# A change to a kernel

A Trainium2 kernel in Tile for eight cores. Each change is traced through the code before it is run; then its result is given, and at the end why.

## The inputs

From the reference program:

~~~python
kernel_name = 'mk_macaron_d1_jaxref_r2_1cf9a4'
~~~

The reference program's inputs, by name, type and shape, before any split over the cores:

~~~text
L0_attn_x: bfloat16 [4, 2048, 512]
L0_attn_ln_w: bfloat16 [512]
L0_attn_ln_b: bfloat16 [512]
L0_attn_W_in: bfloat16 [2048, 512]
L0_attn_W_conv: bfloat16 [1024, 4]
L0_attn_b_conv: bfloat16 [1024]
L0_attn_W_xproj: bfloat16 [64, 1024]
L0_attn_W_dt: bfloat16 [1024, 32]
L0_attn_b_dt: bfloat16 [1024]
L0_attn_A_log: bfloat16 [1024, 16]
L0_attn_D_skip: bfloat16 [1024]
L0_attn_W_out: bfloat16 [512, 1024]
L0_ffn_W_r: bfloat16 [512, 512]
L0_ffn_W_k: bfloat16 [512, 512]
L0_ffn_W_v: bfloat16 [512, 512]
L0_ffn_mu_r: bfloat16 [512]
L0_ffn_mu_k: bfloat16 [512]
~~~

## The kernel

This version passes the check below. Parts that the changes do not touch are left out, as marked.

~~~python
import numpy as np
import concourse.bass as bass
from concourse import mybir
from concourse.libnrt import (
    PhysicalAddress,
    get_dma_mask_from_physical,
    logical_to_physical_core_id,
)
BF = mybir.dt.bfloat16
F32 = mybir.dt.float32
ALU = mybir.AluOpType
ACT = mybir.ActivationFunctionType
POOL = mybir.EngineType.Pool
SP = mybir.EngineType.SP
P = 128
L = 2048
D = 512
TS = [512, 512, 512, 512]
NCH = len(TS)
OFF = [sum(TS[:c]) for c in range(NCH)]
TM = max(TS)
HM = TM // 2
N = 16
EPS = 1e-5
GRP = 4
NG = N // GRP
def input_shard_spec():
    b = ("core_a", "core_b")
    return {
        "L0_attn_x": (b, None, None),
        "L0_attn_W_conv": ("hbm", None),
        "L0_attn_b_conv": ("hbm",),
        "L0_attn_W_xproj": (None, "hbm"),
        "L0_attn_W_dt": ("hbm", None),
        "L0_attn_b_dt": ("hbm",),
        "L0_attn_A_log": ("hbm", None),
        "L0_attn_D_skip": ("hbm",),
    }
def _narrow(mask, n):
    out = 0
    for i in range(16):
        if mask >> i & 1 and n:
            out |= 1 << i
            n -= 1
    return out
def _phys(logical):
    return logical_to_physical_core_id(logical)
class Arm:
    def __init__(self, arm):
        self.arm = arm
        self.rank = arm.logical % 8
        self.base = arm.logical - self.rank
        self.h = self.rank % 2
        self.b = self.rank // 2
    def phys(self, rank):
        return PhysicalAddress.from_phys(_phys(self.base + rank), node_id=self.arm.node_id_4)
    def mask(self, src, dst, n):
        s, d = _phys(self.base + src), _phys(self.base + dst)
        if s == d:
            return _narrow(0xFFFF, n)
        return _narrow(get_dma_mask_from_physical(s, d), n)
    def dst(self, rank, n):
        pa = self.phys(rank)
        return dict(pid=pa.pnc, routing_id=pa.rid, dma_engine_mask=self.mask(self.rank, rank, n))
def kernel(tc, ins, outs):
    nc = tc.nc
    from contextlib import ExitStack
    with ExitStack() as st:
        K(tc, nc, ins, outs, st).run()
DG = (P + 1) * GRP
NE = 8
AHEAD_A = 5
AHEAD_X = 3
LAG = 6
class K:
    def __init__(self, tc, nc, ins, outs, st):
        self.tc, self.nc, self.ins, self.out, self.st = tc, nc, ins, outs[0], st
        self.x1r, self.fr, self.xts = {}, {}, {}
    def run(self):
        tc, nc, st = self.tc, self.nc, self.st
        self.W = st.enter_context(tc.tile_pool(name="w", bufs=1))
        self.S = st.enter_context(tc.tile_pool(name="s", bufs=2))
        self.PS = st.enter_context(tc.tile_pool(name="ps", bufs=2, space=bass.MemoryType.PSUM))
        self.DR = st.enter_context(tc.tile_pool(name="dr", bufs=2, space=bass.MemoryType.DRAM))
        W = self.W
        self.xn_all = [W.tile([P, 2, 4 * HM], BF, name=f"xn_all{c}") for c in range(2)]
        self.dbl_in = [W.tile([P, TM // P, 64], F32, name=f"dbl_in{c}") for c in range(3)]
        self.y_all = [W.tile([P, 2, 4 * HM], BF, name=f"y_all{c}") for c in range(2)]
        self.halo_in = [W.tile([P, 4], BF, name=f"halo_in{c}") for c in range(NCH + 1)]
        self.obuf = self.DR.tile([8, NCH, P, HM // P, D], BF, name="obuf", bufs=1)
        nc.gpsimd.memset(self.halo_in[0][:], 0.0)
        shared = [t[:] for t in self.xn_all + self.dbl_in + self.y_all + self.halo_in]
        shared.append(self.obuf[:])
        with tc.collective(replica_groups=[list(range(8))], shared_outs=shared, sems=5 * NCH + 2) as cc:
            self.cc = cc
            with tc.manual_schedule():
                self.body()
    def sem(self, kind, c):
        return self.cc.sems["xdyho".index(kind) * NCH + c]
    def late_sem(self, kind):
        return self.cc.sems[5 * NCH + "yo".index(kind)]
    def wk(self, shape, dtype, name="wk"):
        return self.PS.tile(shape, dtype, name=name, tag="wk", bufs=3)
    def setup(self):
        nc, W, S, ins = self.nc, self.W, self.S, self.ins
# ... lines 106 to 110 left out
        hx = S.tile([P, D], BF, name="hx", tag="th_b", bufs=2)
        nc.sync.dma_start(out=hx[0:1, :], in_=x[0][TS[0] // 2 - 1:TS[0] // 2, :])
        hy = S.tile([P, D], BF, name="hy", tag="u", bufs=2)
        def nat(src, shape, eng):
            t = S.tile(shape, BF, name="nat", tag="hh", bufs=4)
            eng.dma_start(out=t[:], in_=src)
            return t
        def sq(key):
            return ins[key][:].rearrange("(j p) c -> p j c", p=P)
        def raw(name, key, n, eng):
            t = W.tile([P, n], BF, name=name + "_b")
            eng.dma_start(out=t[:], in_=ins[key][:].rearrange("(k p) -> p k", p=P))
            return t
        muk_b = raw("muk", "L0_ffn_mu_k", 4, nc.scalar)
        mur_b = raw("mur", "L0_ffn_mu_r", 4, nc.scalar)
        natk = nat(sq("L0_ffn_W_k"), [P, 4, D], nc.scalar)
        natr = nat(sq("L0_ffn_W_r"), [P, 4, D], nc.sync)
        tab = np.zeros((8, P, 1), np.float32)
        for r in range(8):
            tab[r, :, 0] = r % 2
        tab = nc.inline_tensor(tab, name="half_masks")
        hm = W.tile([P, 1], F32, name="hm")
        nc.sync.dma_start(out=hm[:], in_=tab[bass.ds(pid, 1)].squeeze(0))
        natv = nat(sq("L0_ffn_W_v"), [P, 4, D], nc.sync)
        def src_in(z):
            return ins["L0_attn_W_in"][bass.ds(h * D + z * 2 * D, D), :].rearrange("(j p) c -> p j c", p=P)
        nat0 = nat(src_in(0), [P, 4, D], nc.sync)
        for c in range(1, NCH):
            nc.sync.dma_start(out=hy[c - 1:c, :], in_=x[0][bass.ds(h * (TS[c] // 2) + OFF[c] - 1, 1), :])
        ident32 = S.tile([P, P], F32, name="ident32", bufs=1, tag="x2")
# ... lines 141 to 143 left out
        self.ident = W.tile([P, P], BF, name="ident")
        nc.gpsimd.tensor_copy(self.ident[:], ident32[:])
        self.state = W.tile([P, 4, N], F32, name="state")
        nc.gpsimd.memset(self.state[:], 0.0)
        self.mhalf = W.tile([P, 2], F32, name="mhalf")
        nc.gpsimd.memset(self.mhalf[:], -0.5)
        self.junk = W.tile([P, 1], F32, name="junk")
        self.carry = W.tile([P, 4, 3], BF, name="carry")
        nc.gpsimd.memset(self.carry[:], 0.0)
        def f32(src, n, name):
            t = W.tile([P, n], F32, name=name)
            nc.vector.tensor_copy(t[:], src[:])
            return t
        def one_minus(src, name):
            t = W.tile([P, 4], F32, name=name)
            nc.vector.tensor_scalar(out=t[:], in0=src[:], scalar1=-1.0, scalar2=1.0, op0=ALU.mult, op1=ALU.add)
            return t
        muk = f32(muk_b, 4, "muk")
# ... lines 162 to 172 left out
        wcb = W.tile([P, 4, 4], BF, name="wcb")
        nc.gpsimd.dma_start(out=wcb[:], in_=ins["L0_attn_W_conv"][:].rearrange("(k p) j -> p k j", p=P))
        bconv_b = raw("bconv", "L0_attn_b_conv", 4, nc.gpsimd)
        natx = S.tile([P, D], BF, name="natx", tag="u", bufs=2)
        nc.gpsimd.dma_start(out=natx[0:64, :], in_=ins["L0_attn_W_xproj"][:])
        natd = W.tile([P, 4, 32], BF, name="natd")
        nc.gpsimd.dma_start(out=natd[:], in_=ins["L0_attn_W_dt"][:].rearrange("(k p) r -> p k r", p=P))
        alb = W.tile([P, 4, N], BF, name="alb")
# ... lines 181 to 196 left out
        def transpose_in(natt, emit):
            for k in range(4):
                ps = self.wk([P, 4 * P], BF)
                for j in range(4):
                    nc.tensor.transpose(out=ps[:, j * P:(j + 1) * P], in_=natt[:, j, k * P:(k + 1) * P],
                                        identity=self.ident[:])
                emit(k, ps)
        self.wrm, self.wrp, self.wkm, self.wkp, self.wv = (
            W.tile([P, 4, D], BF, name=n) for n in ("wrm", "wrp", "wkm", "wkp", "wv"))
        def two(dm, dp, m, m1):
            def emit(k, ps):
                evac(dm[:, k, :], ps[:], m[:, k:k + 1], "a")
                evac(dp[:, k, :], ps[:], m1[:, k:k + 1], "v")
            return emit
# ... lines 211 to 213 left out
        self.halo = W.tile([P, 4, NCH], BF, name="halo")
        def to_halo(xb, n, c):
            ps = self.wk([P, 4, 8], BF)
            for k in range(4):
                nc.tensor.transpose(out=ps[:, k, 0:n], in_=xb[:, k * P:(k + 1) * P], identity=self.ident[:n, :n])
            nc.vector.tensor_copy(self.halo[:, :, c:c + n], ps[:, :, 0:n])
# ... lines 220 to 222 left out
        self.xnT0 = S.tile([P, 4, HM + 1], BF, name="xnT", tag="xnT_f", bufs=1)
# ... lines 224 to 228 left out
        self.win = W.tile([P, 4, 2, D], BF, name="win")
        self.bin = W.tile([P, 2, 4], F32, name="bin")
        def rest():
# ... lines 232 to 244 left out
            self.A = W.tile([P, 4, N], F32, name="A")
# ... lines 246 to 250 left out
        def project(z, natt, lnw, wait=True):
            bps = self.PS.tile([P, 4], F32, name="bps", tag="yp", bufs=1)
            for k in range(4):
                ps = self.wk([P, 4 * P], BF)
                for j in range(4):
                    nc.tensor.transpose(out=ps[:, j * P:(j + 1) * P], in_=natt[:, j, k * P:(k + 1) * P],
                                        identity=self.ident[:])
                raw_t = S.tile([P, D], BF, name="raww", tag="th_b", bufs=2)
                nc.vector.tensor_copy(raw_t[:], ps[:])
                nc.scalar.activation(self.win[:, k, z, :], ps[:], ACT.Identity, scale=lnw[:, k:k + 1])
                def bias(k=k, raw_t=raw_t, bps=bps, z=z):
                    for j in range(4):
                        nc.tensor.matmul(bps[:, j:j + 1], raw_t[:, j * P:(j + 1) * P], lnb_b[:, k:k + 1],
                                         start=(k == 0 and j == 0), stop=(k == 3), skip_group_check=True)
                    if k == 3:
                        nc.vector.tensor_copy(self.bin[:, z, :], bps[:])
                if wait:
                    yield
                bias()
        def rest_of():
            wc = f32(wcb[:].rearrange("p k j -> p (k j)"), 16, "wc")
            self.bconv = f32(bconv_b, 4, "bconv")
            self.convd = W.tile([P, 4, 4, P], BF, name="convd")
            for k in range(4):
                for j in range(4):
                    nc.vector.tensor_scalar(out=self.convd[:, k, j, :], in0=self.ident[:],
                                            scalar1=wc[:, 4 * k + j:4 * k + j + 1],
                                            scalar2=1.0, op0=ALU.mult, op1=ALU.mult)
            self.wx = W.tile([P, 4, 64], BF, name="wx")
            ps = self.wk([P, 4, 64], BF)
            for k in range(4):
                nc.tensor.transpose(out=ps[:, k, :], in_=natx[0:64, k * P:(k + 1) * P], identity=self.ident[:64, :64])
            nc.vector.tensor_copy(self.wx[:], ps[:])
            self.wdt = W.tile([32, 4, P], BF, name="wdt")
            ps = self.wk([32, 4, P], BF)
            for k in range(4):
                nc.tensor.transpose(out=ps[:, k, :], in_=natd[:, k, :], identity=self.ident[:])
            nc.vector.tensor_copy(self.wdt[:], ps[:])
            self.warm(8)
            nc.vector.tensor_scalar(out=self.A[:], in0=self.A[:], scalar1=-1.0, scalar2=None, op0=ALU.mult)
            self.bdt = f32(bdt_b, 4, "bdt")
            dsk = f32(dsk_b, 4, "dsk")
            self.dskd = W.tile([P, 4, P], BF, name="dskd")
            for k in range(4):
                nc.vector.tensor_scalar(out=self.dskd[:, k, :], in0=self.ident[:], scalar1=dsk[:, k:k + 1],
                                        scalar2=1.0, op0=ALU.mult, op1=ALU.mult)
            yield
        self.sent = self.ffn_done = self.swapped = False
        return rest()
    def norm_rows(self, hy, to_halo):
        for xb in self.norm(hy[0:NCH - 1, :], "_b", NCH - 1, True):
            yield
        to_halo(xb, NCH - 1, 1)
    def preload(self, func):
        self.nc.scalar.activation(self.junk[:], self.mhalf[:, 0:1], func)
    def late(self):
        nc, W, S = self.nc, self.W, self.S
        self.wout = W.tile([P, 2, 4, D], BF, name="wout")
        ts = []
        for o in range(2):
            off = self.h * D if o == 0 else (1 - self.h) * D
            t = S.tile([P, 4, D], BF, name="nat", tag=("y", "x2")[o], bufs=1)
# ... lines 313 to 315 left out
        zero = S.tile([P, DG], BF, name="zero", tag="th_b", bufs=2)
        nc.gpsimd.memset(zero[:], 0.0)
        self.dz = [self.DR.tile([NG * TM // P, P * DG], BF, name=f"dz{i}", bufs=1) for i in range(2)]
# ... lines 319 to 323 left out
        for o in range(2):
            for k in range(4):
                ps = self.wk([P, D], BF)
                for j in range(4):
                    nc.tensor.transpose(out=ps[:, j * P:(j + 1) * P], in_=ts[o][:, j, k * P:(k + 1) * P],
                                        identity=self.ident[:])
                nc.scalar.copy(out=self.wout[:, o, k, :], in_=ps[:])
                yield
    def load_x(self, c):
        nc, H = self.nc, TS[c] // 2
        xt = self.S.tile([P, HM // P, D], BF, name="xt", tag="xt", bufs=1)
        src = self.ins["L0_attn_x"][0][bass.ds(self.h * H + OFF[c], H), :].rearrange("(i p) d -> p i d", p=P)
        nc.sync.dma_start(out=xt[:, 0:H // P, :], in_=src)
        self.xts[c] = xt
    def stats(self, a, who, p=P):
        nc = self.nc
        bs = self.S.tile([P, 6], F32, name="bs", tag="bs" + who, bufs=2)
        mv = self.S.tile([P, 2], F32, name="mv", tag="mv" + who, bufs=3)
        nc.vector.bn_stats(out=bs[:p, :], in_=a)
        nc.vector.bn_aggr(out=mv[:p, :], in_=bs[:p, :])
        return mv
    def norm(self, a, who, p=P, fast=False):
        nc = self.nc
        mv = self.stats(a, who, p)
        r = self.S.tile([P, 3], F32, name="rr", tag="rr" + who, bufs=2)
# ... lines 349 to 352 left out
        xb = self.S.tile([P, D], BF, name="xb", tag="xb" + who, bufs=2)
# ... lines 354 to 358 left out
            nc.vector.tensor_scalar(out=xb[:p, :], in0=a, scalar1=mv[:p, 0:1], scalar2=r[:p, 0:1],
                                    op0=ALU.subtract, op1=ALU.mult)
        else:
            nc.scalar.activation(xb[:p, :], a, ACT.Identity, scale=r[:p, 0:1], bias=r[:p, 2:3])
        yield xb[:p, :]
    def to_channels(self, src, i, dst):
        nc = self.nc
        ps = self.wk([P, 4, P], BF)
        for k in range(4):
            nc.tensor.transpose(out=ps[:, k, :], in_=src[:, k * P:(k + 1) * P], identity=self.ident[:])
        nc.scalar.copy(out=dst[:, :, i * P:(i + 1) * P], in_=ps[:])
    def ffn(self, xnT, H, fast, emit, who):
        nc, S = self.nc, self.S
        nb, mg = H // P, 512 // H
        ka = S.tile([P, 4, HM], BF, name="ka", tag="ka" + who, bufs=1)
        krs = []
        def square(m, kr):
            eng = nc.vector if fast else nc.gpsimd
            eng.tensor_tensor(out=ka[:, m:m + mg, :H], in0=kr, in1=kr, op=ALU.mult)
        for m2 in range(0, 4, mg):
            ps = self.wk([P, mg, H], F32)
            for mi in range(mg):
                m = m2 + mi
                for k in range(4):
                    nc.tensor.matmul(ps[:, mi, :], self.wkm[:, k, m * P:(m + 1) * P], xnT[:, k, 1:H + 1],
                                     start=(k == 0), stop=False)
                for k in range(4):
                    nc.tensor.matmul(ps[:, mi, :], self.wkp[:, k, m * P:(m + 1) * P], xnT[:, k, 0:H],
                                     start=False, stop=(k == 3))
                if mi % (mg // 2) == mg // 2 - 1 and mi < mg - 1:
                    yield "hold"
            kr = S.tile([P, mg * H], BF, name="kr", tag="kr" + who, bufs=1)
            kr = kr[:].rearrange("p (m t) -> p m t", m=mg)
            nc.scalar.activation(kr, ps[:], ACT.Relu)
            yield
            square(m2, kr)
        ths = []
        for i in range(nb):
            ps = self.wk([P, D], F32)
            for k in range(4):
                nc.tensor.matmul(ps[:], xnT[:, k, 1 + i * P:1 + (i + 1) * P], self.wrm[:, k, :],
                                 start=(k == 0), stop=False)
            yield "hold"
            for k in range(4):
                nc.tensor.matmul(ps[:], xnT[:, k, i * P:(i + 1) * P], self.wrp[:, k, :], start=False, stop=(k == 3))
            th = S.tile([P, D], BF, name="th", tag="th" + who, bufs=2)
            nc.scalar.activation(th[:], ps[:], ACT.Tanh, scale=0.5)
            ths.append(th)
            yield
        def block(i):
            ps = self.wk([P, D], F32)
            for k in range(4):
                nc.tensor.matmul(ps[:], ka[:, k, i * P:(i + 1) * P], self.wv[:, k, :], start=(k == 0), stop=(k == 3))
            yield "hold"
            if not fast:
                for _ in range(4):
                    yield "hold"
            g = S.tile([P, D], F32, name="g", tag="g" + who, bufs=2 if who == "_f" else 1)
            nc.vector.scalar_tensor_tensor(out=g[:], in0=ths[i][:], scalar=1.0, in1=ps[:], op0=ALU.add, op1=ALU.mult)
            yield
            yield from emit(i, g)
        self.ffn_done = True
        yield from self.stagger([block(i) for i in range(nb)], 1 if fast else 3)
    def stagger(self, gens, gap):
        live, step = [], 0
        while gens or live:
            if gens and step % gap == 0:
                live.append(gens.pop(0))
            said = []
            for g in list(live):
# ... lines 429 to 431 left out
                else:
                    said.append(w)
            if said or gens:
                yield "hold" if "hold" in said else None
            step += 1
    def front(self, c, fast=False):
        nc, S, tc, cc = self.nc, self.S, self.tc, self.cc
        T = TS[c]
        H, nb, nt = T // 2, T // 2 // P, T // P
        eng = nc.vector if fast else nc.gpsimd
        xt = self.xts[c]
        def start(i):
            norm = self.norm(xt[:, i, :], "_f")
            next(norm)
            yield
            next(norm)
            for _ in range(5):
                yield
            xb = next(norm)
            yield
            self.to_channels(xb, i, xnT[:, :, 1:])
            yield
        if c == 0:
            xnT = self.xnT0
        else:
            xnT = S.tile([P, 4, HM + 1], BF, name="xnT", tag="xnT_f", bufs=1)
            nc.scalar.copy(out=xnT[:, :, 0:1], in_=self.halo[:, :, c:c + 1])
            yield from self.stagger([start(i) for i in range(nb)], 1)
        x1r = S.tile([P, HM // P, D], BF, name="x1r", tag="x1r", bufs=3)
        self.x1r[c] = x1r
        xs_flat = S.tile([P, 4 * HM], BF, name="xs_own", tag="xs_own", bufs=1)[:, :4 * H]
        xs_own = xs_flat.rearrange("p (k t) -> p k t", k=4)
        def emit(i, g):
# ... lines 465 to 470 left out
            sc = S.tile([P, 8], F32, name="sc", tag="sc", bufs=2)
            xb = S.tile([P, D], BF, name="xb", tag="xb_f", bufs=2)
            ts, pool = eng.tensor_scalar, nc.gpsimd
            def power(o, i_):
                pool.tensor_tensor(out=sc[:, o:o + 1], in0=sc[:, i_:i_ + 1], in1=self.mhalf[:, 0:1], op=ALU.pow)
# ... lines 476 to 498 left out
            self.to_channels(xb, i, xs_own)
            nc.scalar.activation(x1r[:, i, :], g[:], ACT.Identity, scale=sc[:, 4:5], bias=sc[:, 5:6])
            yield
        yield from self.ffn(xnT, H, fast, emit, "_f")
        if c + 1 < NCH:
            self.load_x(c + 1)
        yield
        xf = self.xn_all[c % 2][:, :, :4 * H]
        xa = xf.rearrange("p f (k t) -> p f k t", k=4)
        for arm in tc.SwitchCoreId([POOL], n=128):
            a = Arm(arm)
# ... lines 510 to 512 left out
        if fast:
            self.preload(ACT.Silu)
            self.sent = True
        for _ in range(5):
            yield
        xs = S.tile([P, 4, TM + 3], BF, name="xs", tag="xs", bufs=1)
        xc, zs, de, uT = [], [], [], []
        nc.scalar.copy(out=xs[:, :, 0:3], in_=self.carry[:])
        for m in range(4):
            ps = self.wk([P, 2, H], F32)
            for k in range(4):
                nc.tensor.matmul(ps[:], self.win[:, k, 0, m * P:(m + 1) * P], xa[:, :, k, :],
                                 start=(k == 0), stop=(k == 3))
            nc.scalar.activation(xs[:, m, 3:3 + T].rearrange("p (f t) -> p f t", f=2), ps[:], ACT.Identity,
                                 bias=self.bin[:, 0, m:m + 1])
            yield
        nc.scalar.copy(out=self.carry[:], in_=xs[:, :, T:T + 3])
        def batch(mm, act):
            pss = []
            yield "want"
            for m in range(4):
# ... lines 534 to 536 left out
                ps = self.wk([P, T], F32)
                mm(m, ps)
                pss.append(ps)
                if m < 2:
                    yield "lock"
            for m in range(1, 4):
                act(m, pss[m])
            yield
        def conv(m, ps):
            for j in range(4):
                nc.tensor.matmul(ps[:], self.convd[:, m, j, :], xs[:, m, j:j + T], start=(j == 0), stop=(j == 3))
        def silu_x(m, ps):
            t = S.tile([P, TM], BF, name="xc", tag="xc", bufs=6)
            nc.scalar.activation(t[:, :T], ps[:], ACT.Silu, bias=self.bconv[:, m:m + 1])
            xc.append(t[:, :T])
        yield from batch(conv, silu_x)
        ps = self.wk([P, nt, 64], F32)
        for tb in range(nt):
            for k in range(4):
                nc.tensor.matmul(ps[:, tb, :], xc[k][:, tb * P:(tb + 1) * P], self.wx[:, k, :],
                                 start=(k == 0), stop=(k == 3))
        mine = S.tile([P, TM // P, 64], F32, name="mine", tag="u", bufs=2)[:, :nt]
        nc.scalar.copy(out=mine, in_=ps[:])
        yield
        yield
        di = self.dbl_in[c % 3][:, :nt]
        for arm in tc.SwitchCoreId([POOL], n=128):
            a = Arm(arm)
            cc.remote_dma(di, mine, remote_sem=self.sem("d", c), **a.dst(a.rank ^ 1, NE))
        cc.wait_inc(self.sem("d", c), NE, acquire=[di])
        def zin(m, ps):
            for k in range(4):
                nc.tensor.matmul(ps[:].rearrange("p (f t) -> p f t", f=2), self.win[:, k, 1, m * P:(m + 1) * P],
                                 xa[:, :, k, :], start=(k == 0), stop=(k == 3))
        def silu_z(m, ps):
            t = S.tile([P, TM], BF, name="zs", tag="zs", bufs=6)
            nc.scalar.activation(t[:, :T], ps[:], ACT.Silu, bias=self.bin[:, 1, m:m + 1])
            zs.append(t[:, :T])
        if fast:
            self.preload(ACT.Softplus)
        else:
            yield from batch(zin, silu_z)
        yield
        dbl = S.tile([P, TM // P, 64], BF, name="dbl", tag="dbl", bufs=2)
        nc.vector.tensor_tensor(out=dbl[:, :nt], in0=mine, in1=di, op=ALU.add)
        yield
        ps = self.wk([64, nt, P], BF)
        for tb in range(nt):
            nc.tensor.transpose(out=ps[:, tb, :], in_=dbl[:, tb, :], identity=self.ident[:])
        dT = S.tile([P, TM], BF, name="dT", tag="kr_f", bufs=1)[0:64]
        nc.scalar.copy(out=dT[:, :T], in_=ps[:].rearrange("r b t -> r (b t)"))
        cd = self.DR.tile([N, TM], BF, name="cd", bufs=2)
        nc.sync.dma_start(out=cd[:, :T], in_=dT[48:64, :T])
        bd, cr = [], []
        if c > 0:
            dz = self.dz[c % 2]
            for tb in range(nt):
                nc.sync.dma_start(out=dz[:].rearrange("(g b) (t s) -> t b g s", g=NG, s=DG)[:, tb, :, 0:GRP],
                                  in_=dbl[:, tb, 32:48].rearrange("p (g n) -> p g n", n=GRP))
        def bc(g):
            t = S.tile([P, TM * GRP], BF, name="bd", tag="bd", bufs=5)
            if c == 0:
                t = t[:].rearrange("p (b n t) -> p b n t", n=GRP, t=P)
                for tb in range(nt):
                    nc.gpsimd.affine_select(
                        out=t[:, tb],
                        in_=dbl[:, tb, 32 + g * GRP:32 + (g + 1) * GRP].unsqueeze(2).to_broadcast([P, GRP, P]),
                        pattern=[[0, GRP], [-1, P]], compare_op=ALU.is_equal, fill=0.0, base=0, channel_multiplier=1)
                t = t.rearrange("p b n t -> p b t n")
            else:
                nb4 = TM // P
                t = t[:].rearrange("p (b t n) -> p b t n", n=GRP, t=P)
                nc.sync.dma_start(out=t[:, :nt].rearrange("p b t n -> p b (t n)"),
                                  in_=dz[g * nb4:g * nb4 + nt, 0:P * P * GRP].rearrange("b (t f) -> t b f", t=P))
            bd.append(t)
            t = S.tile([P, GRP, TM], BF, name="cr", tag="cr", bufs=5)
            nc.sync.dma_start(out=t[:, :, :T], in_=cd[g * GRP:(g + 1) * GRP, :T].partition_broadcast(P))
            cr.append(t)
        self.fr[c] = (xc, zs, de, uT, bd, cr, bc)
        for g in range(NG if fast else 1):
            bc(g)
        yield
        def dtp(m, ps):
            nc.tensor.matmul(ps[:], self.wdt[:, m, :], dT[0:32, :T], start=True, stop=True)
        def softplus(m, ps):
            t = S.tile([P, TM], BF, name="de", tag="de", bufs=6)
            nc.scalar.activation(t[:, :T], ps[:], ACT.Softplus, bias=self.bdt[:, m:m + 1])
            de.append(t[:, :T])
        if fast:
            ps = self.wk([P, T], F32)
            dtp(0, ps)
            softplus(0, ps)
            self.preload(ACT.Exp)
        else:
            yield from batch(dtp, softplus)
        def turn(m):
            if not fast and m == 0:
                for _ in range(4):
                    yield
            u = S.tile([P, TM], BF, name="u", tag="u", bufs=2)[:, :T]
            nc.vector.tensor_tensor(out=u, in0=de[m], in1=xc[m], op=ALU.mult)
            yield
            if not fast:
                yield
            ps = self.wk([P, nt, P], BF)
            for tb in range(nt):
                nc.tensor.transpose(out=ps[:, tb, :], in_=u[:, tb * P:(tb + 1) * P], identity=self.ident[:])
            t = S.tile([P, TM // P, P], BF, name="uT", tag="uT", bufs=6)
            if fast and m == 0:
                nc.vector.tensor_copy(t[:, :nt], ps[:])
            else:
                nc.scalar.copy(out=t[:, :nt], in_=ps[:])
            uT.append(t)
            yield
        def later():
            yield "want"
            pss = []
            for m in range(1, 4):
                pss.append(self.wk([P, T], F32))
                dtp(m, pss[-1])
            for m in range(1, 4):
                softplus(m, pss[m - 1])
            yield
            yield from self.stagger([turn(m) for m in range(1, 4)], 1)
            yield from batch(zin, silu_z)
# ... lines 662 to 666 left out
    def scan(self):
        nc, S, tc, cc = self.nc, self.S, self.tc, self.cc
        its = [(c, m, n) for c in range(NCH) for m in range(4) for n in range(N)]
        dA, px, hh, accs, yps, ys = {}, {}, {}, [], {}, {}
        fronts, backs = [], [self.later(), self.late()]
        s0 = {}
        def entry(c, m):
            de = self.fr[c][2][m]
            d0 = S.tile([P, 1 + N], F32, name="d0", tag="d0", bufs=2)
            nc.scalar.copy(out=d0[:, 0:1], in_=de[:, 0:1])
            nc.scalar.activation(d0[:, 1:], self.A[:, m, :], ACT.Exp, scale=d0[:, 0:1])
            t = S.tile([P, N], BF, name="s0", tag="s0", bufs=2)
            nc.gpsimd.tensor_tensor(out=t[:], in0=d0[:, 1:], in1=self.state[:, m, :], op=ALU.mult)
            s0[c, m] = t
        def ex(g):
            c, m, n = its[g]
            t = S.tile([P, TM], F32, name="dA", tag="dA", bufs=AHEAD_A + 1)[:, :TS[c]]
            nc.scalar.activation(t, self.fr[c][2][m], ACT.Exp, scale=self.A[:, m, n:n + 1])
            dA[g] = t
        def dbx(g):
            c, m, n = its[g]
            uT, bd = self.fr[c][3:5]
            t = self.PS.tile([P, TM], F32, name="px", tag="px", bufs=4)[:, :TS[c]]
            nt = TS[c] // P
            for tb in ([] if fronts and backs else [0]) + list(range(nt)):
                nc.tensor.matmul(t[:, tb * P:(tb + 1) * P], uT[m][:, tb, :], bd[n // GRP][:, tb, :, n % GRP],
                                 start=True, stop=True)
                if tb == nt - 1 and c and m:
                    nc.tensor.matmul(t[:, 0:1], self.ident[:], s0[c, m][:, n:n + 1], start=False, stop=True,
                                     skip_group_check=True)
            px[g] = t
        def acc(g):
            c, m, n = its[g]
            xc, zs = self.fr[c][0:2]
            if n == 0:
                yps[c, m] = self.PS.tile([P, TM], F32, name="yp", tag="yp", bufs=1)[:, :TS[c]]
                nc.tensor.matmul(yps[c, m], self.dskd[:, m, :], xc[m], start=True, stop=False)
            nc.tensor.matmul(yps[c, m], self.ident[:], hh[g][:, n % GRP, :], start=False, stop=(n == N - 1))
        def gate(c, m):
            H = TS[c] // 2
            if m == 0:
                ys[c] = S.tile([P, 2, 4 * HM], BF, name="y", tag="y", bufs=1)[:, :, :4 * H]
            nc.vector.tensor_tensor(out=ys[c][:, :, m * H:(m + 1) * H], in0=yps[c, m].rearrange("p (f t) -> p f t", f=2),
                                    in1=self.fr[c][1][m].rearrange("p (f t) -> p f t", f=2), op=ALU.mult)
        def swap(c, k0=0, k1=4):
            H = TS[c] // 2
            ya, y = self.y_all[c % 2][:, :, k0 * H:k1 * H], ys[c][:, :, k0 * H:k1 * H]
            sem = self.late_sem("y") if k0 else self.sem("y", c)
            for arm in tc.SwitchCoreId([POOL], n=128):
                a = Arm(arm)
                cc.remote_dma(ya[:, 1], y[:, 1 - a.h], remote_sem=sem, **a.dst(a.rank ^ 1, NE))
                cc.remote_dma(ya[:, 0], y[:, a.h], remote_sem=sem, **a.dst(a.rank, NE))
            cc.wait_inc(sem, 2 * NE, acquire=[ya])
        said = {id(fronts): None, id(backs): None}
        def run(gens):
            other = backs if gens is fronts else fronts
            if said[id(other)] == "lock":
                return False
            if said[id(gens)] == "want" and said[id(other)] == "hold":
                return False
            while gens:
                said[id(gens)] = next(gens[0], "end")
                if said[id(gens)] != "end":
                    return True
                gens.pop(0)
            said[id(gens)] = None
            return False
        def flush(gens):
            other = backs if gens is fronts else fronts
            while gens:
                if not run(gens) and gens:
                    run(other)
        tasks = []
        def due(g, f):
            tasks.append((g, f))
        def do_tasks(g):
            while True:
                ready = [t for t in tasks if t[0] <= g]
                if not ready:
                    return
                t = min(ready, key=lambda t: t[0])
                tasks.remove(t)
                t[1]()
        total = len(its)
        for g in range(AHEAD_A):
            ex(g)
        for g in range(AHEAD_X):
            dbx(g)
        for g in range(total):
            c, m, n = its[g]
            i = g % (4 * N)
            if i == 0 and c + 1 < NCH:
                fronts.append(self.front(c + 1))
            if i == 4 * N - AHEAD_A - 1:
                flush(fronts)
            if c and n == 4 and m < 3:
                entry(c, m + 1)
            if g + AHEAD_A < total:
                ex(g + AHEAD_A)
            if g + AHEAD_X < total:
                dbx(g + AHEAD_X)
            if n % GRP == 0:
                hh[g] = S.tile([P, GRP * TM], BF, name="hh", tag="hh", bufs=4)[:, :GRP * TS[c]].rearrange(
                    "p (j t) -> p j t", j=GRP)
            else:
                hh[g] = hh[g - 1]
            nc.vector.tensor_tensor_scan(out=hh[g][:, n % GRP, :], data0=dA.pop(g), data1=px.pop(g),
                                         initial=self.state[:, m, n:n + 1] if c and m == 0 else 0.0, op0=ALU.mult, op1=ALU.add)
            if n % GRP == GRP - 1:
                q = n // GRP
                if c + 1 < NCH:
                    nc.gpsimd.tensor_copy(self.state[:, m, q * GRP:(q + 1) * GRP], hh[g][:, :, TS[c] - 1])
                eng = nc.vector if g == total - 1 else nc.gpsimd
                eng.tensor_tensor(out=hh[g], in0=hh[g], in1=self.fr[c][5][q][:, :, :TS[c]], op=ALU.mult)
                for j in range(GRP):
                    due(g + LAG + (j if q else 3 + j // 2), lambda k=g - GRP + 1 + j: acc(k))
                if m == 3 and q and c + 1 < NCH:
                    due(max(g + 1, g - i + 4 * N - AHEAD_A), lambda c=c, q=q: self.fr[c + 1][6](q))
                if n == N - 1:
                    due(g + LAG + GRP + 1, lambda c=c, m=m: gate(c, m))
                    if c == NCH - 1 and m == 2:
                        def send(c=c):
                            flush(backs)
                            swap(c, 0, 3)
                            backs.append(self.wait(2))
                            backs.append(self.back(c, True))
                        due(g + LAG + GRP + 3, send)
                    elif c == NCH - 1 and m == 3:
                        def send(c=c):
                            swap(c, 3, 4)
                            self.swapped = True
                        due(g + LAG + GRP + 3, send)
                    elif m == 3:
                        def send(c=c):
                            swap(c)
                            backs.append(self.wait(4))
                            backs.append(self.back(c))
                        due(g + LAG + GRP + 3, send)
            do_tasks(g)
            run(fronts)
            if i % 2 == 0 and i < 24 or i % 8 == 7:
                run(fronts)
            run(backs)
            if c == NCH - 1 and i % 3 == 2 and 16 < i < 54:
                run(backs)
        do_tasks(1 << 30)
        flush(backs)
    def wait(self, n):
        for _ in range(n):
            yield
    def back(self, c, fast=False):
        nc, S, tc, cc = self.nc, self.S, self.tc, self.cc
        T = TS[c]
        H, nb = T // 2, T // 2 // P
        eng = nc.vector if fast else nc.gpsimd
        ya = self.y_all[c % 2][:, :, :4 * H].rearrange("p o (k t) -> p o k t", k=4)
        x1r = self.x1r.pop(c)
        xnT = S.tile([P, 4, HM + 1], BF, name="xnT", tag="xnT_b", bufs=1)
        x2 = S.tile([P, HM // P, D], F32, name="x2", tag="x2", bufs=1)
        def halo():
            last = S.tile([P, 4], BF, name="last", tag="last", bufs=2)
            nc.scalar.copy(out=last[:], in_=xnT[:, :, H])
            if not fast:
                yield
            for arm in tc.SwitchCoreId([POOL], n=128):
                a = Arm(arm)
                to = c if a.h == 0 else c + 1
                if to < NCH:
                    cc.remote_dma(self.halo_in[to][:], last[:], remote_sem=self.sem("h", to), **a.dst(a.rank ^ 1, 4))
        def project(ps, i, ks, stop):
            for o in range(2):
                for k in ks:
                    nc.tensor.matmul(ps[:], ya[:, o, k, i * P:(i + 1) * P], self.wout[:, o, k, :],
                                     start=False, stop=stop and o == 1 and k == ks[-1])
                if o == 0 and len(ks) > 1:
                    yield "hold"
        def start(i):
            ps = self.wk([P, D], F32)
            nc.tensor.matmul(ps[:], self.ident[:], x1r[:, i, :], start=True, stop=False)
            if fast:
                yield from project(ps, i, range(3), False)
                while not self.swapped:
                    yield "hold"
                if i == nb - 1:
                    self.warm(10)
                yield from project(ps, i, [3], True)
                norm = self.norm(ps[:], "_b", fast=True)
                next(norm)
                nc.scalar.copy(out=x2[:, i, :], in_=ps[:])
                yield "hold"
                next(norm)
                yield "hold"
                xb = next(norm)
                yield
                self.to_channels(xb, i, xnT[:, :, 1:])
                if i == nb - 1:
                    yield from halo()
                yield
                return
            else:
                yield from project(ps, i, range(4), True)
                yield "hold"
                xb = S.tile([P, D], BF, name="xb", tag="xb_b", bufs=2)
                sm = S.tile([P, 6], F32, name="sm", tag="rr_b", bufs=2)
                ts = nc.gpsimd.tensor_scalar
                nc.scalar.activation(x2[:, i, :], ps[:], ACT.Identity, accum_out=sm[:, 0:1])
                ts(out=sm[:, 1:2], in0=sm[:, 0:1], scalar1=-1.0 / D, scalar2=1.0, op0=ALU.mult, op1=ALU.mult)
                for _ in range(4):
                    yield
                nc.scalar.activation(xb[:], x2[:, i, :], ACT.Square, bias=sm[:, 1:2], accum_out=sm[:, 2:3])
                ts(out=sm[:, 3:4], in0=sm[:, 2:3], scalar1=1.0 / D, scalar2=EPS, op0=ALU.mult, op1=ALU.add)
                nc.gpsimd.tensor_tensor(out=sm[:, 4:5], in0=sm[:, 3:4], in1=self.mhalf[:, 0:1], op=ALU.pow)
                nc.gpsimd.tensor_tensor(out=sm[:, 5:6], in0=sm[:, 4:5], in1=sm[:, 1:2], op=ALU.mult)
                for _ in range(5):
                    yield
                nc.scalar.activation(xb[:], x2[:, i, :], ACT.Identity, scale=sm[:, 4:5], bias=sm[:, 5:6])
                yield
            self.to_channels(xb, i, xnT[:, :, 1:])
            yield
        yield from self.stagger([start(i) for i in (range(nb)[::-1] if fast else range(nb))], 1 if fast else 2)
# ... lines 887 to 890 left out
        for arm in tc.SwitchCoreId([POOL], n=128):
            a = Arm(arm)
            if a.h == 1 or c > 0:
                cc.wait_inc(self.sem("h", c), 4, acquire=[hi[:]])
        if not fast:
            for _ in range(4):
                yield
        nc.scalar.copy(out=xnT[:, :, 0], in_=hi[:])
        ot = S.tile([P, HM // P, D], BF, name="ot", tag="ot", bufs=1)
        ob = self.obuf
        def send(i0, i1, sem):
            for arm in tc.SwitchCoreId([POOL], n=128):
                a = Arm(arm)
                cc.remote_dma(ob[a.rank, c][:, i0:i1], ot[:, i0:i1], remote_sem=sem, **a.dst(0, NE))
        def store(i0, i1, sem):
            for arm in tc.SwitchCoreId([POOL, SP], n=128):
                a = Arm(arm)
                if a.rank == 0:
                    cc.wait_inc(sem, 8 * NE, acquire=[ob[:, c, :, i0:i1]])
                    for h in range(2):
                        for i in range(i0, i1):
                            t0 = OFF[c] + h * H + i * P
                            nc.sync.dma_start(out=self.out[:, t0:t0 + P, :],
                                              in_=ob[:, c, :, i, :].rearrange("(b h) p d -> h b p d", h=2)[h])
        def emit(i, g):
            eng.tensor_tensor(out=ot[:, i, :], in0=g[:], in1=x2[:, i, :], op=ALU.add)
            if fast:
                send(i, i + 1, self.late_sem("o") if i else self.sem("o", c))
            yield
        yield from self.ffn(xnT, H, fast, emit, "_b")
        yield
        if fast:
# ... lines 923 to 930 left out
    def warm(self, n):
        ps = self.wk([P, D], F32)
        for _ in range(n):
            self.nc.tensor.matmul(ps[:], self.ident[:], self.win[:, 0, 0, :], start=True, stop=True)
    def body(self):
        rest = self.setup()
        for _ in self.front(0, True):
            next(rest, None)
        self.scan()
~~~

## The check

Each version is built for the chip and then run in the instruction-level simulator with its race detector on. The run must end, and the outputs must be finite and agree with the reference within bounds. A version can fail by a data race, a semaphore race, a deadlock, NaN or inf, wrong values, a read of memory that it has not written, or a refusal by the build. The simulator fills memory that was never written with NaN and refuses most reads of bytes that still belong to an earlier tile. Tile gives a tile its slot at its first write; tiles of one tag take their slots in the order in which the code first writes them, while other ready work may be reordered; a deadlock over slots is found when the kernel is built. The race detector takes semaphore waits and drains, with what follows from them, as order. Queue order serves between TensorE's matmuls and transposes, except in the row-tile case below; on another engine it does not order a compute instruction's write after an earlier compute instruction's read, whatever the distance. It also counts as data races, when nothing orders them, two engines on one PSUM bank and 32-partition quadrant, reads included; two matmuls from different row tiles of one tiling mode into one bank and quadrant; and two Pool instructions in which different Q7 cores both read or both write the same 16 partitions, the cores being counted from each operand's start partition. A wait on an engine's compute instruction covers its earlier compute instructions. Most reads of SBUF or PSUM bytes last written under another tensor's name are refused, padding included.

## Change 1, to the kernel above

~~~diff
--- before.py
+++ after.py
@@ -71,11 +71,13 @@
 NE = 8
 AHEAD_A = 5
 AHEAD_X = 3
+BUDGET = 1600
 LAG = 6
 class K:
     def __init__(self, tc, nc, ins, outs, st):
         self.tc, self.nc, self.ins, self.out, self.st = tc, nc, ins, outs[0], st
         self.x1r, self.fr, self.xts = {}, {}, {}
+        self.used = 0
     def run(self):
         tc, nc, st = self.tc, self.nc, self.st
         self.W = st.enter_context(tc.tile_pool(name="w", bufs=1))
@@ -335,6 +337,12 @@
         src = self.ins["L0_attn_x"][0][bass.ds(self.h * H + OFF[c], H), :].rearrange("(i p) d -> p i d", p=P)
         nc.sync.dma_start(out=xt[:, 0:H // P, :], in_=src)
         self.xts[c] = xt
+    def mm(self, out, lhsT, rhs, **kw):
+        self.used += rhs.free_size() if hasattr(rhs, "free_size") else int(np.prod(rhs.shape[1:]))
+        self.nc.tensor.matmul(out, lhsT, rhs, **kw)
+    def tp(self, **kw):
+        self.used += P
+        self.nc.tensor.transpose(**kw)
     def stats(self, a, who, p=P):
         nc = self.nc
         bs = self.S.tile([P, 6], F32, name="bs", tag="bs" + who, bufs=2)
@@ -365,7 +373,7 @@
         nc = self.nc
         ps = self.wk([P, 4, P], BF)
         for k in range(4):
-            nc.tensor.transpose(out=ps[:, k, :], in_=src[:, k * P:(k + 1) * P], identity=self.ident[:])
+            self.tp(out=ps[:, k, :], in_=src[:, k * P:(k + 1) * P], identity=self.ident[:])
         nc.scalar.copy(out=dst[:, :, i * P:(i + 1) * P], in_=ps[:])
     def ffn(self, xnT, H, fast, emit, who):
         nc, S = self.nc, self.S
@@ -380,10 +388,10 @@
             for mi in range(mg):
                 m = m2 + mi
                 for k in range(4):
-                    nc.tensor.matmul(ps[:, mi, :], self.wkm[:, k, m * P:(m + 1) * P], xnT[:, k, 1:H + 1],
+                    self.mm(ps[:, mi, :], self.wkm[:, k, m * P:(m + 1) * P], xnT[:, k, 1:H + 1],
                                      start=(k == 0), stop=False)
                 for k in range(4):
-                    nc.tensor.matmul(ps[:, mi, :], self.wkp[:, k, m * P:(m + 1) * P], xnT[:, k, 0:H],
+                    self.mm(ps[:, mi, :], self.wkp[:, k, m * P:(m + 1) * P], xnT[:, k, 0:H],
                                      start=False, stop=(k == 3))
                 if mi % (mg // 2) == mg // 2 - 1 and mi < mg - 1:
                     yield "hold"
@@ -396,11 +404,11 @@
         for i in range(nb):
             ps = self.wk([P, D], F32)
             for k in range(4):
-                nc.tensor.matmul(ps[:], xnT[:, k, 1 + i * P:1 + (i + 1) * P], self.wrm[:, k, :],
+                self.mm(ps[:], xnT[:, k, 1 + i * P:1 + (i + 1) * P], self.wrm[:, k, :],
                                  start=(k == 0), stop=False)
             yield "hold"
             for k in range(4):
-                nc.tensor.matmul(ps[:], xnT[:, k, i * P:(i + 1) * P], self.wrp[:, k, :], start=False, stop=(k == 3))
+                self.mm(ps[:], xnT[:, k, i * P:(i + 1) * P], self.wrp[:, k, :], start=False, stop=(k == 3))
             th = S.tile([P, D], BF, name="th", tag="th" + who, bufs=2)
             nc.scalar.activation(th[:], ps[:], ACT.Tanh, scale=0.5)
             ths.append(th)
@@ -408,7 +416,7 @@
         def block(i):
             ps = self.wk([P, D], F32)
             for k in range(4):
-                nc.tensor.matmul(ps[:], ka[:, k, i * P:(i + 1) * P], self.wv[:, k, :], start=(k == 0), stop=(k == 3))
+                self.mm(ps[:], ka[:, k, i * P:(i + 1) * P], self.wv[:, k, :], start=(k == 0), stop=(k == 3))
             yield "hold"
             if not fast:
                 for _ in range(4):
@@ -521,7 +529,7 @@
         for m in range(4):
             ps = self.wk([P, 2, H], F32)
             for k in range(4):
-                nc.tensor.matmul(ps[:], self.win[:, k, 0, m * P:(m + 1) * P], xa[:, :, k, :],
+                self.mm(ps[:], self.win[:, k, 0, m * P:(m + 1) * P], xa[:, :, k, :],
                                  start=(k == 0), stop=(k == 3))
             nc.scalar.activation(xs[:, m, 3:3 + T].rearrange("p (f t) -> p f t", f=2), ps[:], ACT.Identity,
                                  bias=self.bin[:, 0, m:m + 1])
@@ -544,7 +552,7 @@
             yield
         def conv(m, ps):
             for j in range(4):
-                nc.tensor.matmul(ps[:], self.convd[:, m, j, :], xs[:, m, j:j + T], start=(j == 0), stop=(j == 3))
+                self.mm(ps[:], self.convd[:, m, j, :], xs[:, m, j:j + T], start=(j == 0), stop=(j == 3))
         def silu_x(m, ps):
             t = S.tile([P, TM], BF, name="xc", tag="xc", bufs=6)
             nc.scalar.activation(t[:, :T], ps[:], ACT.Silu, bias=self.bconv[:, m:m + 1])
@@ -553,7 +561,7 @@
         ps = self.wk([P, nt, 64], F32)
         for tb in range(nt):
             for k in range(4):
-                nc.tensor.matmul(ps[:, tb, :], xc[k][:, tb * P:(tb + 1) * P], self.wx[:, k, :],
+                self.mm(ps[:, tb, :], xc[k][:, tb * P:(tb + 1) * P], self.wx[:, k, :],
                                  start=(k == 0), stop=(k == 3))
         mine = S.tile([P, TM // P, 64], F32, name="mine", tag="u", bufs=2)[:, :nt]
         nc.scalar.copy(out=mine, in_=ps[:])
@@ -566,7 +574,7 @@
         cc.wait_inc(self.sem("d", c), NE, acquire=[di])
         def zin(m, ps):
             for k in range(4):
-                nc.tensor.matmul(ps[:].rearrange("p (f t) -> p f t", f=2), self.win[:, k, 1, m * P:(m + 1) * P],
+                self.mm(ps[:].rearrange("p (f t) -> p f t", f=2), self.win[:, k, 1, m * P:(m + 1) * P],
                                  xa[:, :, k, :], start=(k == 0), stop=(k == 3))
         def silu_z(m, ps):
             t = S.tile([P, TM], BF, name="zs", tag="zs", bufs=6)
@@ -582,7 +590,7 @@
         yield
         ps = self.wk([64, nt, P], BF)
         for tb in range(nt):
-            nc.tensor.transpose(out=ps[:, tb, :], in_=dbl[:, tb, :], identity=self.ident[:])
+            self.tp(out=ps[:, tb, :], in_=dbl[:, tb, :], identity=self.ident[:])
         dT = S.tile([P, TM], BF, name="dT", tag="kr_f", bufs=1)[0:64]
         nc.scalar.copy(out=dT[:, :T], in_=ps[:].rearrange("r b t -> r (b t)"))
         cd = self.DR.tile([N, TM], BF, name="cd", bufs=2)
@@ -617,7 +625,7 @@
             bc(g)
         yield
         def dtp(m, ps):
-            nc.tensor.matmul(ps[:], self.wdt[:, m, :], dT[0:32, :T], start=True, stop=True)
+            self.mm(ps[:], self.wdt[:, m, :], dT[0:32, :T], start=True, stop=True)
         def softplus(m, ps):
             t = S.tile([P, TM], BF, name="de", tag="de", bufs=6)
             nc.scalar.activation(t[:, :T], ps[:], ACT.Softplus, bias=self.bdt[:, m:m + 1])
@@ -640,7 +648,7 @@
                 yield
             ps = self.wk([P, nt, P], BF)
             for tb in range(nt):
-                nc.tensor.transpose(out=ps[:, tb, :], in_=u[:, tb * P:(tb + 1) * P], identity=self.ident[:])
+                self.tp(out=ps[:, tb, :], in_=u[:, tb * P:(tb + 1) * P], identity=self.ident[:])
             t = S.tile([P, TM // P, P], BF, name="uT", tag="uT", bufs=6)
             if fast and m == 0:
                 nc.vector.tensor_copy(t[:, :nt], ps[:])
@@ -747,7 +755,7 @@
                 t = min(ready, key=lambda t: t[0])
                 tasks.remove(t)
                 t[1]()
-        total = len(its)
+        total, credit = len(its), 0
         for g in range(AHEAD_A):
             ex(g)
         for g in range(AHEAD_X):
@@ -758,6 +766,7 @@
             if i == 0 and c + 1 < NCH:
                 fronts.append(self.front(c + 1))
             if i == 4 * N - AHEAD_A - 1:
+                print("DBG", c, len(fronts), len(backs))
                 flush(fronts)
             if c and n == 4 and m < 3:
                 entry(c, m + 1)
@@ -803,12 +812,18 @@
                             backs.append(self.back(c))
                         due(g + LAG + GRP + 3, send)
             do_tasks(g)
-            run(fronts)
-            if i % 2 == 0 and i < 24 or i % 8 == 7:
-                run(fronts)
-            run(backs)
+            credit = min(credit + BUDGET, BUDGET)
+            def step(gens):
+                self.used = 0
+                run(gens)
+                return self.used
+            credit -= step(fronts)
+            if credit > 0 or c == NCH - 1 or g < 30:
+                credit -= step(backs)
+            if i < 40 and credit > 0:
+                credit -= step(fronts)
             if c == NCH - 1 and i % 3 == 2 and 16 < i < 54:
-                run(backs)
+                step(backs)
         do_tasks(1 << 30)
         flush(backs)
     def wait(self, n):
@@ -836,13 +851,13 @@
         def project(ps, i, ks, stop):
             for o in range(2):
                 for k in ks:
-                    nc.tensor.matmul(ps[:], ya[:, o, k, i * P:(i + 1) * P], self.wout[:, o, k, :],
+                    self.mm(ps[:], ya[:, o, k, i * P:(i + 1) * P], self.wout[:, o, k, :],
                                      start=False, stop=stop and o == 1 and k == ks[-1])
                 if o == 0 and len(ks) > 1:
                     yield "hold"
         def start(i):
             ps = self.wk([P, D], F32)
-            nc.tensor.matmul(ps[:], self.ident[:], x1r[:, i, :], start=True, stop=False)
+            self.mm(ps[:], self.ident[:], x1r[:, i, :], start=True, stop=False)
             if fast:
                 yield from project(ps, i, range(3), False)
                 while not self.swapped:
~~~

### Trace

1. The hunks in order.
 - `BUDGET = 1600` and `self.used = 0`: Python numbers only.
 - `mm` and `tp`: wrappers that add to `self.used` and issue the same matmul or transpose.
 - `to_channels`, `ffn`, the `win` loop, `conv`, `xproj`, `zin`, the `dbl` transposes, `dtp`, `turn`, `project` and `start`: calls redirected to the wrappers with the same operands, on tag `wk` (PSUM, 3 slots).
 - `scan`: `credit = 0`, a `DBG` print, and new pacing of `fronts` and `backs`. No tile, semaphore or shape is added.

2. Do the wrappers alter operands? `self.nc.tensor.matmul(out, lhsT, rhs, **kw)` passes everything through, with `start`/`stop` unchanged. Every `rhs` is a sliced AP, so a count comes from `free_size()` or from `shape[1:]`. `batch(mm, act)` has a parameter `mm`, which is distinct from `self.mm`. The `dT` and `dbl` operands are those of before. Inside `scan`, `credit` is a plain local and `step` only returns `self.used`. This closes; all that remains is emission order.

3. New loop: `credit = min(credit + BUDGET, BUDGET)`, then a front step, then a back step if `credit > 0 or c == NCH - 1 or g < 30`, then a second front step if `i < 40 and credit > 0`. Old loop: one or two front steps, then a back step always.

4. Can `late` become too late? Its first `nat` tile has tag `"y"`, one slot, and `ys[0]` is first written by `gate(0, 0)`, due at g = 15+6+4+1 = 26. If the transposes of `ts[0]` came after that gate, DVE would wait for PE while PE waited at the next `yp` (one slot) for DVE. First trips by hand:
 - g=0: F1, back says "want", F2.
 - g=1: F3, three `dtp` (1536), credit 64, F4.
 - g=2 to 5: the four stagger yields of `turn`. F10 at g=4 is the first "hold"; F11 at g=5 ends it.
 - g=6: F12 says "hold"; `later` says "want".
 - g=7: F13 says None, so back issues `zin` m=0 and locks; g=8 to g=10 finish the batch.
 
 Credit is far below zero here, but `g < 30` runs backs anyway. `late` starts near g=10, and its loop has four yields for o=0. The old order also has its "want" granted at g=7, so this order is no later. Closed, with about ten iterations of margin against unseen yields.

5. Can the lock protocol livelock? A front in "want" with backs in "hold" returns False and uses 0. Credit then rises by 1600 an iteration until backs run. A locked side always has its own next step available: a front step is unconditional, and a locked back leaves front use at 0. `flush` also runs the other side when refused. No livelock.

6. Middle trip, chunk c=1, with `front(2)` and `back(0)`. Cheap steps F1 to F9 take i=0 to 4. F10 to F17 cost 2048 each and run one per iteration to i=11. The wv blocks open at F18 (i=12) and F21 (i=15), with credit about -4544 at i=12. `send` at i=12 appends the waits and `back(0)`, but credit stays negative until i=17, so backs first run there. The project of `back(0)` falls near i=21 to 25, and the win, conv and zin steps starve backs from about i=28 to 42. About 29 back steps are done by i=63, of roughly 44. `back(0)` therefore spills into chunk 2 in its ffn; its ffn used to end in chunk 1. What does the spill break?

7. `wk` slots. At gap 3, a non-fast ffn holds two blocks open for two steps. Spilled `back(0)` may sit with one or two blocks open through starvation at chunk 2, i=8 to 19, while `front(3)` opens two at F18 and F21. Could four tiles on three slots lock PE? Suppose F21 (i=18) has to wait for a slot. The release is the `scalar_tensor_tensor` of front block 0, emitted at F23, i=20. DVE has scans up to i=20 ahead of it, which need `px` up to 20. `dbx(g + AHEAD_X)` runs before the front step, so at i=18 `px` up to 21 is already ahead of F21 on PE. The `hh` slot for i=20 needs the accs of i=4 to 7, due by i=7+6+3=16. So DVE reaches the release and F21 proceeds. The hand count has only one back block open there, B37 coming after F23, so three slots suffice even without this argument. The unseen yields of emit could shift this by a few steps; the wait still resolves while front advances each iteration, which it does unless refused, and no "want" lies near F21.

8. Slots of other tags under the spill. `x1r` has 3 slots: `front(3)` writes x1r[3] in its emit in chunk 2, and the reader of x1r[0] is the identity matmul of `back(0)` at chunk 1, i≈21 to 23. Closed. After setup, `x2`, `ot`, `xnT_b`, `ka_b` and `kr_b` belong to backs only, and backs run in series. `x2` also held a `nat` of `late`, which is ahead in the same list.

9. Is `y_all` overwritten remotely before it is read? `swap(2)` writes `y_all[0]` in chunk 3 at i=12; its reads are in chunk 1, and the d exchange of `front(3)`, fed by later PE work, follows them. For `y_all[1]`, `back(1)` starts after `back(0)` ends in chunk 2. Its project falls between i≈33 and the first iterations of chunk 3, where `c == NCH - 1` runs backs every time. The y exchange of chunk 2 leaves at chunk 3, i=12, after `gate`, itself after PE accs queued behind that project. The partner waits for it through `cc.wait_inc(sem, 2 * NE, acquire=[ya])` well before its `swap(3, 0, 3)` near i=60. The order holds, with less slack than before.

10. Last trip. In chunk 3 fronts are empty and backs run each iteration, plus at `i % 3 == 2`. `flush(backs)` in the m=2 `send` finishes `back(1)` and `back(2)` before `back(3, True)` is appended. The halo of `back(1)` and `back(2)` goes out on all cores in the same emission order, so each h wait meets a send from an earlier back or one of the same back emitted ahead of the wait. Closed, as far as the printed lines show.

11. Fronts at i=58: `flush(fronts)` still precedes the due `fr[c+1][6](q)` calls at i=59 and later, and `ex(g + AHEAD_A)` for the next chunk at i=59. `print("DBG", ...)` is host output only.

12. Weighing: arithmetic, operands and semaphore values are unchanged. The only real exposure is a slot cycle from backs spilling into the next chunk. The riskiest place is four `wk` tiles in chunk 2, closed by `dbx(g + AHEAD_X)` preceding the front step, with the block release two iterations later. Left-out yields in emit, late and lines 887-890 keep some deadlock risk. Forecast: it passes, with deadlock as the alternative.

Verdict before the run: it passes the check (chance of passing: 62 in 100).

### Result

The version passed the check.

## Why change 1 passed

A near version deadlocked:

~~~text
concourse.bass_interp.DeadlockException: Deadlock detected!
Tile y_1647 (needed by I-1648, InstTensorTensor from kernel.py::717) is waiting for a slot of tag 'y' (without tag= or offset=, a tile's tag is its name) of pool 's' (bufs=1); all of that tag's slots are held by nat_1606.
Tile px_1669 (needed by I-1670, InstMatmult from kernel.py::700) is waiting for a slot of tag 'px' (without tag= or offset=, a tile's tag is its name) of pool 'ps' (bufs=4); all of that tag's slots are held by px_1586, px_1618, px_1641, px_1652.
[cut]
~~~

From that version to this one:

~~~diff
--- before.py
+++ after.py
@@ -819,5 +819,5 @@
                 return self.used
             credit -= step(fronts)
-            if credit > 0 or c == NCH - 1:
+            if credit > 0 or c == NCH - 1 or g < 30:
                 credit -= step(backs)
             if i < 40 and credit > 0:
~~~

The change alters when steps are emitted, so one risk is a one-slot tag whose old holder is released too late. `late` loads a `nat` tile under tag `"y"` with `bufs=1`; `ys[0]` takes that same slot in `gate(0, 0)`, due at g = 15 + 6 + 4 + 1 = 26. `late` waits behind `later` in `backs`, so backs must get enough steps before g = 26.

The matmul steps of the ffn in `front(1)` add 2048 columns each against 1600 gained per iteration, so credit goes negative from about g = 4 and stays there for a dozen iterations. The three `dtp` (1536 columns) belong to `later`, a back step, and fit within one budget. With only `credit > 0 or c == NCH - 1`, backs starve. The clause `or g < 30` steps backs in every one of those iterations, and the transposes that read `nat` are emitted before the gate.

The near version differs by that clause alone. Its message says `y_1647` waits for tag `y`, held by `nat_1606`, and all `px` slots are held. The likely cycle: the gate on VectorE waits for `nat` to be released by transposes emitted later; scans queued behind the gate hold `px`; the `px` matmul blocks TensorE ahead of those transposes. The deciding rule, that tiles of a tag take their slots in first-write order and build-time cycles over slots are refused, comes from the check and the message; that each engine keeps the written order comes from `tc.manual_schedule()`.

On a chip. No chip run of this version is shown, and a pass in the simulator leaves that open.

The trace in hindsight. The forecast was right, and step 4 decided it: it named the one-slot tag `"y"` and the gate, which the near version's message confirms, and `g < 30`, which the one-clause diff confirms. One detail of step 4 is not borne out: it had PE wait at the next `yp`, but the message has the stalled matmul waiting for a `px` slot. `acc` first writes the next `yp` at g = 28, after the `dbx` of that iteration. Step 4's start of `late` near g=10 leaned on left-out lines of `batch`, and its margin for o=0 on left-out lines of `late`. Step 6's counts rest on left-out yields in emit, and step 7's block timing likewise; neither was measured. The pass settles the slot doubt of steps 7 and 12 for this build. Step 12 ranked the `wk` tiles as riskiest, while the near version failed on the `"y"` slot of step 4.

To carry over. When a change paces generators by a budget, find each one-slot tag that a generator shares with other code, and count whether the old tile's last reader is still emitted before the new tile's first write.
